# A change to a kernel

A Trainium2 kernel in raw Bass. Each change is traced through the code before it is run; then its result is given, and at the end why.

## The inputs

From the reference program:

~~~python
kernel_name = 'mk_gnn_resnorm_d2_gnn_r32_5ad928'
~~~

The reference program's inputs, by name, type and shape:

~~~text
x: float32 [3125, 256]
src: int32 [50000]
dst: int32 [50000]
L0_gnn_W1: float32 [256, 256]
L0_gnn_b1: float32 [256]
L0_gnn_W2: float32 [256, 256]
L0_gnn_b2: float32 [256]
L0_gnn_W3: float32 [256, 256]
L0_gnn_b3: float32 [256]
L1_gnn_W_self: float32 [256, 256]
L1_gnn_W_neigh: float32 [256, 256]
~~~

## The kernel

This version passes the check below. Parts that the changes do not touch are left out, as marked.

~~~python
import numpy as np
import concourse.bass as bass
from concourse import mybir
from concourse.alu_op_type import AluOpType as ALU
F32 = mybir.dt.float32
F16 = mybir.dt.float16
I32 = mybir.dt.int32
ACT = mybir.ActivationFunctionType
N = 3125
E = 50000
D = 256
TR = 125
NT = N // TR
HB = D // 128
WIN = 20
NW = -(-N // WIN)
AC = NW * WIN
GE = 256
NG = -(-E // GE)
GK = -(-NG // 128)
GL = NG - 128 * (GK - 1)
ELAST = E - GE * (NG - 1)
NS = NW + NG - 1
AHEAD = 3
RING = AHEAD + 1
NSP = NS + RING
UNROLL = 8
assert NS % UNROLL == 0 and E % 128 < 256 and GK == 2
NOWHERE = 40000
ROUND = 1.5 * 2 ** 23
CT = 4
CW = CT * TR
NC = 1 + (NT - 1) // CT
TOPK = 32
GONE = -3.0e38
def chunk(i):
    if isinstance(i, int) and i < 2:
        return (1, CT) if i == 0 else (0, 1)
    return CT * i - (CT - 1), CT
def first_of(i):
    if isinstance(i, int) and i < 2:
        return CT * i
    return CT * i - (CT - 1)
def gnn(nc, x, src, dst, w1, b1, w2, b2, w3, b3, wself, wneigh, out):
    def sb(name, shape, dt):
        return nc.alloc_sbuf_tensor(name, shape, dt).ap()
    def sem(name):
        return nc.alloc_semaphore(name)
    xparts_dram = [nc.dram_tensor(f"xparts{l}", (NT, TR, 2 * D), F16, kind="Internal").ap() for l in range(3)]
    base_dram = nc.dram_tensor("base", (NT, TR, D), F32, kind="Internal").ap()
    AT = sb("AT", [128, NT * AC], F16)
    X = sb("X", [128, NT * 2 * D], F16)
    S = sb("S", [128, 14 * D], F32)
    W = sb("W", [128, HB, 2 * D], F32)
    W3 = sb("W3", [128, HB, D], F32)
    DG = sb("DG", [128, CT * TR], F32)
    B12 = sb("B12", [128, 2, D], F32)
    B3 = sb("B3", [128, D], F32)
    ident = sb("ident", [128, 128], F32)
    ident16 = sb("ident16", [128, TR], F16)
    zero16 = sb("zero16", [128, TR], F16)
    one16 = sb("one16", [128, 1], F16)
    one32 = sb("one32", [128, 1], F32)
    tabs = sb("tabs", [128, 8, NT], F32)
    deg, dinv, sdeg, rdeg, rneigh = (tabs[0:TR, i, :] for i in range(5))
    mhalf = tabs[0:TR, 5, :]
    phalf = tabs[0:TR, 6, :]
    steps_off = sb("steps_off", [1, NS], I32)
    stats = sb("stats", [128, CT, 6], F32)
    mv = sb("mv", [128, CT, 2], F32)
    rstd = sb("rstd", [128, CT], F32)
    top8 = sb("top8", [128, TOPK // 8, 8], F32)
    ATt = AT.rearrange("p (t c) -> p t c", t=NT)
    Xt = X.rearrange("p (t a d) -> p t a d", t=NT, a=2)
    St = S.rearrange("p (k d) -> p k d", d=D)
# ... lines 76 to 89 left out
    KEYS = NT * WIN
# ... lines 91 to 119 left out
    P = nc.alloc_psum_tensor("P", [128, 8, 512], F32).ap()
# ... lines 121 to 124 left out
    s_dc = sem("dve_constants_ready")
    s_v = sem("dve_step_done")
    s_p = sem("pool_step_done")
    s_zero = sem("at_zeroed")
# ... lines 129 to 136 left out
    s_diag = sem("self_loops_added")
# ... lines 138 to 146 left out
    s_aev = sem("chunk_evacuated")
# ... lines 148 to 155 left out
    s_used = sem("operand_tiles_used")
# ... lines 157 to 163 left out
    s_tc = sem("x1_transpose_copied")
    s_hh = sem("self_and_neighbour_ready")
    s_hn = sem("neighbour_copied")
    s_bs = sem("base_ready")
    s_bst = [sem(f"base_stored{i}") for i in range(2)]
    s_sp = sem("sparse_ready")
    s_wn = sem("neighbour_weights_loaded")
    s_nd = sem("self_loops_removed")
    s_topk = sem("topk_step_done")
    s_out = [sem(f"out_stored{i}") for i in range(2)]
    def edge_rows(a, k):
        n = 128 if k == 0 else GL - 1
        return a[128 * k * GE:(128 * k + n) * GE].rearrange("(g e) -> g e", e=GE), n
    def parts_rows(l, t0, nt):
        return xparts_dram[l][bass.ds(t0, nt), :, :].rearrange("t p e -> p t e")
    def tile_rows(a, t0, nt):
        return a[bass.ds(t0, nt), :, :].rearrange("t p d -> p t d")
# ... lines 181 to 185 left out
    NXG = -(-NT // 4)
    def chunks(eng, step):
        for i in range(3):
            step(i, i)
        with eng.Fori(0, (NC - 3) // 2) as turn:
            step(2 * turn + 3, 3)
            step(2 * turn + 4, 4)
    def slot2(k, j):
        return (first_of(k) + j) % 2
    def ring_slots(k, nt):
        return St[0:TR, 4 * (k % 2):4 * (k % 2) + nt, :]
    def ring_tile(k, j):
        return St[0:TR, 4 * (k % 2) + j, :]
    last_parts = [St[0:TR, 8 + r, :].bitcast(F16).rearrange("p (a d) -> p a d", a=2) for r in range(2)]
    neigh_row = St[0:TR, 10, :]
    neigh_left = St[0:TR, 11, :]
    sparse_row = St[0:TR, 12, :]
    x1T = [DG[:, r * 2 * TR:(r + 1) * 2 * TR].rearrange("p (h n) -> p h n", h=2) for r in range(2)]
    def agg_bank(li, h):
        return P[:, 2 * (li % 2) + h, :]
    with nc.Block() as block:
        @block.sync
        def _(sp):
            for q, a in ((0, src), (1, dst)):
                rows, n = edge_rows(a, 0)
                sp.dma_start(ints[0:n, q, 0, :], rows).then_inc(s_edges, 16)
            sp.wait_ge(s_dc, 1)
            for q, a in ((0, src), (1, dst)):
                rows, n = edge_rows(a, 1)
# ... lines 215 to 224 left out
            for a, dest in ((b1, B12[:, 0, :]), (b2, B12[:, 1, :]), (b3, B3[:, :])):
                sp.dma_start(dest, a.rearrange("(o d) -> o d", o=1).broadcast_to([128, D])).then_inc(s_wts, 16)
            sp.wait_ge(s_add, NS + 1)
            for g in range(NXG):
                nt = min(4, NT - 4 * g)
                if g >= 2:
                    sp.wait_ge(s_x1, 4 * (g - 1))
                sp.dma_start(St[0:TR, 4 * (g % 2):4 * (g % 2) + nt, :],
                             tile_rows(x_t, 4 * g, nt)).then_inc(s_xl[g % 2], 16)
            def reload(l):
                for q in range(NC):
                    t0, nt = (0, 1) if q == 0 else (4 * q - 3, CT)
                    i = {0: 1, 1: 0}.get(q, q)
                    if l < 2:
                        sp.wait_ge(s_st, 16 * (NC * l + max(i + 1, 2 if q < 2 else 0)))
                    else:
                        done = first_of(i) + nt
                        sp.wait_ge(s_st3[0], 16 * ((done + 1) // 2))
                        sp.wait_ge(s_st3[1], 16 * (done // 2))
                    sp.wait_ge(s_used, NC * NC * l + NC * (NC - 1) + q + 1)
                    sp.dma_start(Xt[0:TR, t0:t0 + nt, :, :].rearrange("p t a d -> p t (a d)"),
                                 parts_rows(l, t0, nt)).then_inc(s_re[q], 16)
            for l in range(2):
                for i in range(NC):
                    t0, nt = chunk(i)
                    sp.wait_ge(s_ph, NT * l + first_of(i) + nt)
                    sp.wait_ge(s_pl, NT * l + first_of(i) + nt)
                    sp.dma_start(parts_rows(l, t0, nt),
                                 parts_out[0:TR, 0:nt, :, :].rearrange("p j a d -> p j (a d)")).then_inc(s_st, 16)
                    if l == 0 and i == NC - 1:
                        sp.wait_ge(s_wx, NC)
                        for a, dest in ((wself, W[:, :, 0:D]), (wneigh, W[:, :, D:2 * D])):
                            sp.dma_start(dest, a.rearrange("(h p) d -> p h d", p=128)).then_inc(s_wn, 16)
                reload(l)
            def load_ring(i, rows):
                t0, nt = chunk(i)
                sp.dma_start(ring_slots(i, nt), tile_rows(rows, t0, nt)).then_inc(s_xr[i % 2], 16)
            sp.wait_ge(s_wx, 2 * NC)
            load_ring(0, x_t)
            load_ring(1, x_t)
            for i in range(NC):
                t0, nt = chunk(i)
                for j in range(nt):
                    o = first_of(i) + j
                    sp.wait_ge(s_bs, o + 1)
                    sp.dma_start(tile_rows(base_dram, t0 + j, 1), ring_slots(i, nt)[:, j:j + 1, :]
                                 ).then_inc(s_bst[i % 2], 16)
                    sp.wait_ge(s_ph, 2 * NT + o + 1)
                    sp.wait_ge(s_pl, 2 * NT + o + 1)
                    sp.dma_start(parts_rows(2, t0 + j, 1), last_parts[o % 2].rearrange("p a d -> p (a d)")
                                 .unsqueeze(1)).then_inc(s_st3[o % 2], 16)
                if i + 2 < NC:
                    sp.wait_ge(s_bst[i % 2], 16 * sum(chunk(c)[1] for c in range(i % 2, i + 1, 2)))
                    load_ring(i + 2, x_t)
            reload(2)
            for r in range(2):
                sp.wait_ge(s_bst[r], 16 * sum(chunk(c)[1] for c in range(r, NC, 2)))
            load_ring(0, base_dram)
            load_ring(1, base_dram)
            for i in range(NC):
                t0, nt = chunk(i)
                sp.wait_ge(s_ln, NT + first_of(i) + nt)
                sp.dma_start(tile_rows(out_t, t0, nt), ring_slots(i, nt)).then_inc(s_out[i % 2], 16)
                if i + 2 < NC:
# ... lines 289 to 293 left out
        def _(pool):
            done = [0]
            def link(ins):
                done[0] += 1
                ins.then_inc(s_p, 1)
                pool.wait_ge(s_p, done[0])
            link(pool.memset(ident[:, :], 0.0))
            link(pool.affine_select(out=ident[:, :], in_=ident[:, :], compare_op=ALU.not_equal, fill=1.0,
                                    base=0, pattern=[[-1, 128]], channel_multiplier=1))
            link(pool.iota(iota_s, pattern=[[1, NS]], base=0, channel_multiplier=0,
                           allow_small_or_imprecise_dtypes=True))
            link(pool.iota(gidx, pattern=[[128, 2]], base=0, channel_multiplier=1,
                           allow_small_or_imprecise_dtypes=True))
            link(pool.iota(iota_key, pattern=[[1, KEYS]], base=1, channel_multiplier=0,
                           allow_small_or_imprecise_dtypes=True))
            pool.iota(iota_lo, pattern=[[1, 128]], base=0, channel_multiplier=0,
                      allow_small_or_imprecise_dtypes=True).then_inc(s_pc, 1)
            half = NT * AC // 4
            pool.memset(AT[:, 0:2 * half].bitcast(F32), 0.0).then_inc(s_zero, 1)
            pool.wait_ge(s_tab, 1)
            pool.sem_inc(s_lo, 1)
            with pool.Fori(0, NS // UNROLL) as turn:
                s = turn * UNROLL
                pool.wait_ge(s_lo, s + 1)
                pool.nop(nofuse=True)
                pool.tensor_copy(turn_lo, steptab[:, 1, :, bass.ds(s, UNROLL)]).then_inc(s_turn, 1)
                pool.wait_ge(s_turn, turn + 1)
                for u in range(UNROLL):
                    pool.wait_ge(s_key, s + u + 1)
                    pool.nop(nofuse=True)
                    for h in range(2):
                        last = pool.tensor_scalar(lohot[:, u % RING, h, 0:TR], iota_lo[:, 0:TR],
                                                  turn_lo[:, h, u:u + 1], None, ALU.is_equal)
                    last.then_inc(s_lo, 1)
            pool.wait_ge(s_degc, 1)
            link(pool.tensor_tensor(dinv, deg, mhalf, ALU.pow))
            pool.tensor_tensor(sdeg, deg, phalf, ALU.pow).then_inc(s_pow, 1)
            def finish_rstd(k, li, nt):
                pool.wait_ge(s_mv, li + 1)
                pool.nop(nofuse=True)
                pool.tensor_scalar(rstd[0:TR, 0:nt], mv[0:TR, 0:nt, 1], 1e-5, None, ALU.add).then_inc(s_p, 1)
                pool.wait_ge(s_p, done[0] + 1 + li)
                pool.tensor_tensor(rstd[0:TR, 0:nt], rstd[0:TR, 0:nt], mhalf[:, 0:nt], ALU.pow).then_inc(s_rs, 1)
            def layer3(i, k):
                t0, nt = chunk(i)
                if k == 0:
                    pool.wait_ge(s_wts, 16 * 6)
                pool.wait_ge(s_xr[k % 2], 8 * (i + 2 - k % 2))
                pool.tensor_tensor(ring_slots(k, nt), ring_slots(k, nt),
                                   B3[0:TR, :].unsqueeze(1).broadcast_to([TR, nt, D]), ALU.add).then_inc(s_xb, 1)
                finish_rstd(k, i, nt)
                for j in range(nt):
                    o = first_of(i) + j
                    pool.wait_ge(s_ph, 2 * NT + o + 1)
                    pool.tensor_tensor(last_parts[slot2(k, j)][:, 1, :], sparse_row,
                                       last_parts[slot2(k, j)][:, 0, :], ALU.subtract).then_inc(s_pl, 1)
            chunks(pool, layer3)
            def layer4(i, k):
                finish_rstd(k, NC + i, chunk(i)[1])
            chunks(pool, layer4)
        @block.scalar
        def _(act):
            with act.Fori(0, NS // UNROLL) as turn:
                s = turn * UNROLL
                for u in range(UNROLL):
                    act.wait_ge(s_cnt, s + u + 1)
                    act.activation(counted[0:TR, u % RING, :], P[0:TR, u % RING, 0:KEYS], ACT.Copy).then_inc(s_cp, 1)
            for c in range(NXG):
                n = min(CW, N - CW * c)
                act.wait_ge(s_drow, c + 1)
                act.activation(S[0:1, 8 * D + 512 * (c % 2):8 * D + 512 * (c % 2) + n], P[0:1, c % 2, 0:n],
                               ACT.Copy).then_inc(s_dcp, 1)
            act.wait_ge(s_rd, 1)
            for t in range(NT):
                act.wait_ge(s_xl[t // 4 % 2], 16 * (t // 8 + 1))
                act.activation(Xt[0:TR, t, 0, :], St[0:TR, t % 8, :], ACT.Copy,
                               scale=dinv[:, t:t + 1]).then_inc(s_xh, 1)
            def high_parts(i, k, l):
                t0, nt = chunk(i)
                act.wait_ge(s_wx, NC * l + i + 1)
                if l or k:
                    act.wait_ge(s_st, 16 * (NC * l + i))
                for j in range(nt):
                    act.activation(parts_out[0:TR, j, 0, :], P[0:TR, 6 + j // 2, (j % 2) * D:(j % 2 + 1) * D],
                                   ACT.Copy, scale=rdeg[:, bass.ds(t0 + j, 1)]).then_inc(s_ph, 1)
            def layer1(i, k):
                t0, nt = chunk(i)
                act.wait_ge(s_used, NC * (i + 1))
                if k:
                    act.wait_ge(s_w1, i)
                act.activation(aggT[:, :, 0:nt * TR], P[:, 2 * (k % 2):2 * (k % 2) + 2, 0:nt * TR],
                               ACT.Copy).then_inc(s_aev, 1)
                high_parts(i, k, 0)
            chunks(act, layer1)
            chunks(act, lambda i, k: high_parts(i, k, 1))
            def layer3(i, k):
                nt = chunk(i)[1]
                def copy_transposed(j):
                    o = first_of(i) + j
                    act.wait_ge(s_tr, o + 1)
                    act.activation(x1T[slot2(k, j)], P[:, 4 + slot2(k, j), 0:2 * TR]
                                   .rearrange("p (h n) -> p h n", h=2), ACT.Copy).then_inc(s_tc, 1)
                copy_transposed(0)
                for j in range(nt):
                    o = first_of(i) + j
                    act.wait_ge(s_bs, o + 1)
                    if k or j:
                        act.wait_ge(s_sp, o)
                    act.activation(neigh_row, P[0:TR, 6 + slot2(k, j), D:2 * D], ACT.Copy).then_inc(s_hn, 1)
                    if j + 1 < nt:
                        copy_transposed(j + 1)
                    act.wait_ge(s_sp, o + 1)
                    if k >= 3:
                        act.wait_ge(s_st3[slot2(k, j)], 8 * (o - slot2(k, j)))
                    elif o >= 2:
                        act.wait_ge(s_st3[o % 2], 16 * (o // 2))
                    act.activation(last_parts[slot2(k, j)][:, 0, :], sparse_row, ACT.Copy).then_inc(s_ph, 1)
            chunks(act, layer3)
        @block.vector
        def _(dve):
            done = [0]
            def link(ins):
                done[0] += 1
                ins.then_inc(s_v, 1)
                dve.wait_ge(s_v, done[0])
            dve.memset(ints[0:GL, 0, 1, :], 0)
            link(dve.memset(ints[0:GL, 1, 1, :], NOWHERE))
            dve.memset(lastd[0:1, 0:1], 0)
            dve.memset(mhalf, -0.5)
            dve.memset(phalf, 0.5)
            dve.memset(zero16[:, :], 0.0)
            dve.memset(one16[:, :], 1.0)
            dve.memset(one32[:, :], 1.0).then_inc(s_dc, 1)
            quarter = NT * AC // 4
            dve.memset(steptab[:, :, :, NS:NSP], 0.0)
            dve.memset(AT[:, 2 * quarter:4 * quarter].bitcast(F32), 0.0).then_inc(s_zero, 1)
            dve.wait_ge(s_edges, 16 * 6)
            dve.wait_ge(s_prev, 32)
            dve.wait_ge(s_pc, 1)
            srcf, dstf = flts[:, 0, :, :], flts[:, 1, :, :]
            for k, n in ((0, 128), (1, GL)):
                dve.tensor_copy(srcf[0:n, k, :], ints[0:n, 0, k, :])
# ... lines 436 to 454 left out
                link(dve.scalar_tensor_tensor(gprev[0:n, k:k + 1], gprev[0:n, k:k + 1], -1.0,
                                              gidx[0:n, k:k + 1], ALU.add, ALU.add))
                link(dve.tensor_scalar(tmpk[0:n, :], iota_s[0:n, :], gprev[0:n, k:k + 1], None, ALU.is_gt))
                link(dve.scalar_tensor_tensor(grouphot[0:n, k, :], iota_s[0:n, :], gend[0:n, k:k + 1],
                                              tmpk[0:n, :], ALU.is_le, ALU.mult))
                dve.tensor_scalar(gcol16[0:n, k, :], iota_s[0:n, 0:128], 0.0, gidx[0:n, k:k + 1],
                                  ALU.mult, ALU.add).then_inc(s_v, 1)
                done[0] += 1
            dve.tensor_copy(ident16[:, :], ident[:, 0:TR]).then_inc(s_diag, 1)
            dve.wait_ge(s_sel, 1)
            link(dve.scalar_tensor_tensor(bstep, P[:, 6, 0:NS], -1.0, iota_s, ALU.mult, ALU.add))
            link(dve.tensor_scalar(steps_off[0:1, :], bstep[0:1, :], float(WIN), None, ALU.mult))
            for h in range(2):
                link(dve.tensor_tensor(tmpk, bstep, P[:, 4 + h, 0:NS], ALU.is_equal))
                link(dve.scalar_tensor_tensor(steptab[:, 0, h, 0:NS], P[:, h, 0:NS], 1.0, tmpk,
# ... lines 470 to 472 left out
            def keyhots(s, slot):
                for h in range(2):
                    last = dve.tensor_scalar(keyhot[:, slot, h, :], iota_key,
                                             steptab[:, 0, h, bass.ds(s, 1)], None, ALU.is_equal)
                last.then_inc(s_key, 1)
            for s in range(AHEAD):
                keyhots(s, s)
            dve.wait_ge(s_zero, 2)
            dve.sem_inc(s_add, 1)
            with dve.Fori(0, NS // UNROLL) as turn:
# ... lines 483 to 487 left out
                for u in range(UNROLL):
                    keyhots(s + u + AHEAD, (u + AHEAD) % RING)
                    dve.wait_ge(s_cp, s + u + 1)
                    dve.wait_ge(s_add, s + u + 1)
                    place = ATt[0:TR, :, bass.ds(cols[u], WIN)]
                    dve.tensor_tensor(place, place, counted[0:TR, u % RING, :]
                                      .rearrange("p (t c) -> p t c", c=WIN), ALU.add).then_inc(s_add, 1)
            def diagonal(op, s_done):
                step = AC + TR
                d = AT[0:TR, 0:(NT - 1) * step].rearrange("p (t c) -> p t c", c=step)[:, :, 0:TR]
                dve.tensor_tensor(d, d, ident16[0:TR, :].unsqueeze(1).broadcast_to([TR, NT - 1, TR]), op)
                d = AT[0:TR, (NT - 1) * step:(NT - 1) * step + TR]
                dve.tensor_tensor(d, d, ident16[0:TR, :], op).then_inc(s_done, 1)
            dve.wait_ge(s_add, NS + 1)
            diagonal(ALU.add, s_diag)
            dve.wait_ge(s_dcol, 1)
            link(dve.tensor_copy(deg, P[0:TR, 2, 0:NT]))
            dve.sem_inc(s_degc, 1)
            link(dve.reciprocal(rdeg, deg))
            link(dve.tensor_scalar(rneigh, deg, -1.0, 1.0, ALU.add, ALU.max))
            link(dve.reciprocal(rneigh, rneigh))
            dve.wait_ge(s_pow, 1)
            dve.sem_inc(s_rd, 1)
            for t in range(NT):
                dve.wait_ge(s_xh, t + 1)
                dve.scalar_tensor_tensor(Xt[0:TR, t, 1, :], St[0:TR, t % 8, :], dinv[:, t:t + 1],
                                         Xt[0:TR, t, 0, :], ALU.mult, ALU.subtract).then_inc(s_x1, 1)
            def diagonals(i):
                t0, nt = chunk(i)
                for j in range(nt):
                    last = dve.tensor_scalar(DGt[0:TR, j, :], ident[0:TR, 0:TR], sdeg[:, bass.ds(t0 + j, 1)],
                                             None, ALU.mult)
                last.then_inc(s_dg, 1)
            def low_parts(i, l):
                t0, nt = chunk(i)
                for j in range(nt):
                    if j % 2 == 0:
                        dve.wait_ge(s_ph, NT * l + first_of(i) + min(j + 2, nt))
                    dve.scalar_tensor_tensor(parts_out[0:TR, j, 1, :],
                                             P[0:TR, 6 + j // 2, (j % 2) * D:(j % 2 + 1) * D],
                                             rdeg[:, bass.ds(t0 + j, 1)], parts_out[0:TR, j, 0, :],
                                             ALU.mult, ALU.subtract).then_inc(s_pl, 1)
            def layer1(i, k):
                nt = chunk(i)[1]
                if k:
                    dve.wait_ge(s_w1, i)
                diagonals(i)
                dve.wait_ge(s_w1, i + 1)
                if k:
                    dve.wait_ge(s_wx, i)
                dve.tensor_scalar(hT[:, :, 0:nt * TR], P[:, 4:6, 0:nt * TR], 0.0, None, ALU.max).then_inc(s_h, 1)
                low_parts(i, 0)
            chunks(dve, layer1)
            def layer2(i, k):
                nt = chunk(i)[1]
                if k:
                    dve.wait_ge(s_used, NC * (NC + i))
                diagonals(i)
                dve.wait_ge(s_used, NC * (NC + i + 1))
                dve.wait_ge(s_wx, NC + i)
                b = 2 * ((NC + k) % 2)
                dve.tensor_scalar(hT[:, :, 0:nt * TR], P[:, b:b + 2, 0:nt * TR], 0.0, None, ALU.max
                                  ).then_inc(s_h, 1)
                low_parts(i, 1)
            chunks(dve, layer2)
            def normalise(i, k, li, bank, scale, count):
                t0, nt = chunk(i)
                base = done[0]
                for j in range(nt):
                    last = dve.scalar_tensor_tensor(ring_tile(k, j),
                                                    P[0:TR, bank + j // 2, (j % 2) * D:(j % 2 + 1) * D],
                                                    scale[:, bass.ds(t0 + j, 1)], ring_tile(k, j),
                                                    ALU.mult, ALU.add)
                last.then_inc(s_aev, 1)
                dve.wait_ge(s_aev, NC + li + 1)
                for j in range(nt):
                    last = dve.bn_stats(stats[0:TR, j, :], ring_tile(k, j))
                last.then_inc(s_v, 1)
                dve.wait_ge(s_v, base + li + 1)
                dve.nop(nofuse=True)
                for j in range(nt):
                    last = dve.bn_aggr(mv[0:TR, j, :], stats[0:TR, j, :])
                last.then_inc(s_mv, 1)
                dve.wait_ge(s_rs, li + 1)
                dve.wait_ge(s_mv, li + 1)
                for j in range(nt):
                    dve.tensor_scalar(ring_tile(k, j), ring_tile(k, j), mv[0:TR, j, 0:1], rstd[0:TR, j:j + 1],
                                      ALU.subtract, ALU.mult).then_inc(s_ln, 1)
            rounds = TOPK // 8
            s_top = s_topk
            def layer3(i, k):
                t0, nt = chunk(i)
                dve.wait_ge(s_used, NC * (2 * NC + i + 1))
                dve.wait_ge(s_xb, i + 1)
                normalise(i, k, i, 2 * ((2 * NC + k) % 2), dinv, 0)
                for j in range(nt):
                    o = first_of(i) + j
                    dve.wait_ge(s_hh, o + 1)
                    dve.tensor_tensor(ring_tile(k, j), ring_tile(k, j), P[0:TR, 6 + slot2(k, j), 0:D], ALU.add
                                      ).then_inc(s_bs, 1)
                    dve.wait_ge(s_hn, o + 1)
                    dve.nop(nofuse=True)
                    n = (2 * rounds) * o
                    row = neigh_row
                    for r in range(rounds):
                        dve.max(top8[0:TR, r, :], row).then_inc(s_top, 1)
                        dve.wait_ge(s_top, n + 2 * r + 1)
                        dve.nop(nofuse=True)
                        dve.match_replace(neigh_left, top8[0:TR, r, :], row, GONE).then_inc(s_top, 1)
                        dve.wait_ge(s_top, n + 2 * r + 2)
                        dve.nop(nofuse=True)
                        row = neigh_left
                    dve.wait_ge(s_pl, 2 * NT + o)
                    dve.scalar_tensor_tensor(sparse_row, neigh_left, GONE, neigh_row, ALU.is_le, ALU.mult
                                             ).then_inc(s_sp, 1)
            chunks(dve, layer3)
            dve.wait_ge(s_used, NC * (3 * NC))
            diagonal(ALU.subtract, s_nd)
            def layer4(i, k):
                dve.wait_ge(s_used, NC * (3 * NC + i + 1))
                dve.wait_ge(s_xr[k % 2], 16 * (4 - k % 2) + 8 * (i + 2 - k % 2))
                normalise(i, k, NC + i, 2 * ((3 * NC + k) % 2), rneigh, NT)
            chunks(dve, layer4)
        @block.tensor
        def _(pe):
            pe.wait_ge(s_diag, 1)
            blocks = ((0, 128), (1, GL))
            for q in range(3):
# ... lines 616 to 623 left out
            with pe.Fori(0, NS // UNROLL) as turn:
                s = turn * UNROLL
                for u in range(UNROLL):
# ... lines 627 to 631 left out
                    last.then_inc(s_cnt, 1)
            pe.wait_ge(s_diag, 2)
            for c in range(NXG):
                n = min(CW, N - CW * c)
# ... lines 636 to 647 left out
            def agg_group(k, l, t0, nt, tile, n, first, final):
                if first and l >= 2:
                    for j in range(0, nt, 2):
                        w = min(2, nt - j) * D
                        pe.matmul(P[0:TR, 2 * (k % 2) + j // 2, 0:w], zero16[0:TR, :], AT[0:TR, 0:w],
                                  start=True, stop=False)
                for u in range(n):
                    t = tile + u
                    if l < 2:
                        rhs = AT[0:TR, bass.ds(t * AC + t0 * TR, nt * TR)]
                        for h in range(2):
                            for a in range(2):
                                lhs = X[0:TR, bass.ds(t * 2 * D + a * D + h * 128, 128)]
                                last = pe.matmul(P[:, 2 * (k % 2) + h, 0:nt * TR], lhs, rhs,
                                                 start=first and u == 0 and a == 0,
                                                 stop=final and u == n - 1 and a == 1)
                    else:
                        for j in range(nt):
                            lhs = AT[0:TR, bass.ds(t * AC + (t0 + j) * TR, TR)]
                            for a in range(2):
                                rhs = X[0:TR, bass.ds(t * 2 * D + a * D, D)]
                                last = pe.matmul(P[0:TR, 2 * (k % 2) + j // 2, (j % 2) * D:(j % 2 + 1) * D],
                                                 lhs, rhs, start=False,
                                                 stop=final and u == n - 1 and a == 1
                                                 and (j % 2 == 1 or j == nt - 1))
                return last
            def aggregate(i, k, l, between):
                t0, nt = chunk(i)
                kk = NC * l + k
                for q in range(NC):
                    if k == 0 and l == 0:
                        pe.wait_ge(s_x1, 4 * q + 1)
                    elif k == 0:
                        pe.wait_ge(s_re[q], 16 * l)
                    last = agg_group(kk, l, t0, nt, 0 if q == 0 else 4 * q - 3, 1 if q == 0 else CT,
                                     q == 0, q == NC - 1)
                    last.then_inc(s_used, 1)
                    between(q)
            def diag_bias(bank, l, nt):
                for h in range(2):
                    for j in range(nt):
                        pe.matmul(P[:, bank + h, j * TR:(j + 1) * TR], B12[0:TR, l, 128 * h:128 * h + 128],
                                  DGt[0:TR, j, :], start=False, stop=False)
            def apply_w1(i):
                t0, nt = chunk(i)
                pe.wait_ge(s_aev, i + 1)
                pe.wait_ge(s_dg, i + 1)
                for kt in range(2):
                    for h in range(2):
                        last = pe.matmul(P[:, 4 + h, 0:nt * TR], W[:, kt, 128 * h:128 * h + 128],
                                         aggT[:, kt, 0:nt * TR], start=kt == 0, stop=kt == 1)
                    if kt == 0:
                        diag_bias(4, 0, nt)
                last.then_inc(s_w1, 1)
            def next_operand(i, l):
                nt = chunk(i)[1]
                pe.wait_ge(s_h, NC * l + i + 1)
                if not (isinstance(i, int) and i == 0 and l == 0):
                    pe.wait_ge(s_pl, NT * l + first_of(i))
                for j in range(nt):
                    for kt in range(2):
                        w = W[:, kt, D:2 * D] if l == 0 else W3[:, kt, :]
                        last = pe.matmul(P[0:TR, 6 + j // 2, (j % 2) * D:(j % 2 + 1) * D],
                                         hT[:, kt, j * TR:(j + 1) * TR], w, start=kt == 0, stop=kt == 1)
                last.then_inc(s_wx, 1)
            pe.wait_ge(s_wts, 16 * 6)
            def layer1(i, k):
                def between(q):
                    if k and q == 2:
                        apply_w1(i - 1)
                    if k and q == 5:
                        next_operand(i - 1, 0)
                if k >= 2:
                    pe.wait_ge(s_aev, i - 1)
                aggregate(i, k, 0, between)
            chunks(pe, layer1)
            apply_w1(NC - 1)
            next_operand(NC - 1, 0)
            def layer2(i, k):
                def between(q):
                    if k and q == 3:
                        next_operand(i - 1, 1)
                    if q == 5:
                        pe.wait_ge(s_dg, NC + i + 1)
                        diag_bias(2 * ((NC + k) % 2), 1, chunk(i)[1])
                pe.wait_ge(*((s_aev, 6 + i) if k < 2 else (s_h, NC + i - 1)))
                aggregate(i, k, 1, between)
            chunks(pe, layer2)
            next_operand(NC - 1, 1)
            def transpose_x1(i, k, j):
                o = first_of(i) + j
                pe.wait_ge(s_ln, o + 1)
                if k or j >= 2:
                    pe.wait_ge(s_tc, o - 1)
                for h in range(2):
                    last = pe.transpose(P[:, 4 + slot2(k, j), h * TR:(h + 1) * TR],
                                        ring_tile(k, j)[:, 128 * h:128 * h + 128], ident[0:TR, 0:TR])
                last.then_inc(s_tr, 1)
            def self_and_neighbour(i, k, j):
                o = first_of(i) + j
                pe.wait_ge(s_tc, o + 1)
                if k or j >= 2:
                    pe.wait_ge(s_bs, o - 1)
                    pe.wait_ge(s_hn, o - 1)
                for h in range(2):
                    last = pe.matmul(P[0:TR, 6 + slot2(k, j), :], x1T[slot2(k, j)][:, h, :], W[:, h, :],
                                     start=h == 0, stop=h == 1)
                last.then_inc(s_hh, 1)
            def tile_work(i, k, q):
                nt = chunk(i)[1]
                if 1 <= q <= nt:
                    transpose_x1(i, k, q - 1)
                if 2 <= q <= nt + 1:
                    self_and_neighbour(i, k, q - 2)
            def layer3(i, k):
                pe.wait_ge(*((s_h, 2 * NC - 1 + i) if k < 2 else (s_aev, NC + i - 1)))
                prev = {1: 0, 2: 1, 3: 2, 4: 3}
                aggregate(i, k, 2, (lambda q: tile_work(i - 1, prev[k], q)) if k else (lambda q: None))
            pe.wait_ge(s_wn, 32)
            chunks(pe, layer3)
            for q in range(1, CT + 2):
                tile_work(NC - 1, 4, q)
            pe.wait_ge(s_nd, 1)
            def layer4(i, k):
                pe.wait_ge(s_aev, 2 * NC + i - 1)
                aggregate(i, k, 3, lambda q: None)
            chunks(pe, layer4)
def kernel(x, src, dst, L0_gnn_W1, L0_gnn_b1, L0_gnn_W2, L0_gnn_b2, L0_gnn_W3, L0_gnn_b3, L1_gnn_W_self,
           L1_gnn_W_neigh):
    import concourse.bacc as bacc
    from concourse.bass_utils import run_bass_kernel_spmd as run
    nc = bacc.Bacc("TRN2", target_bir_lowering=False, num_devices=1)
    arrays, args = {}, []
    given = [("x", x), ("src", src), ("dst", dst), ("w1", L0_gnn_W1), ("b1", L0_gnn_b1), ("w2", L0_gnn_W2),
             ("b2", L0_gnn_b2), ("w3", L0_gnn_W3), ("b3", L0_gnn_b3), ("wself", L1_gnn_W_self),
             ("wneigh", L1_gnn_W_neigh)]
    for name, a in given:
        a = np.ascontiguousarray(a)
        arrays[f"in_{name}"] = a
        args.append(nc.dram_tensor(f"in_{name}", a.shape, mybir.dt.from_np(a.dtype), kind="ExternalInput").ap())
    args.append(nc.dram_tensor("out", (N, D), F32, kind="ExternalOutput").ap())
    gnn(nc, *args)
    r = run(nc, [arrays], core_ids=[0])
    return r.results[0]["out"]
~~~

## The check

Each version is built for the chip and then run in the instruction-level simulator with its race detector on. The run must end, and the outputs must be finite and agree with the reference within bounds. A version can fail by a data race, a semaphore race, a deadlock, NaN or inf, wrong values, a read of memory that it has not written, or a refusal by the build. The simulator fills memory that was never written with NaN and refuses most reads of bytes that still belong to an earlier tile.

## Change 1, to the kernel above

~~~diff
--- before.py
+++ after.py
@@ -32,6 +32,7 @@
 CW = CT * TR
 NC = 1 + (NT - 1) // CT
 TOPK = 32
+ZERO_SPLIT = NT * AC // 20 * 8
 GONE = -3.0e38
 def chunk(i):
     if isinstance(i, int) and i < 2:
@@ -59,7 +60,9 @@
     ident = sb("ident", [128, 128], F32)
     ident16 = sb("ident16", [128, TR], F16)
     zero16 = sb("zero16", [128, TR], F16)
+    minus16 = sb("minus16", [128, TR], F16)
     one16 = sb("one16", [128, 1], F16)
+    zero32 = sb("zero32", [128, 1], F32)
     one32 = sb("one32", [128, 1], F32)
     tabs = sb("tabs", [128, 8, NT], F32)
     deg, dinv, sdeg, rdeg, rneigh = (tabs[0:TR, i, :] for i in range(5))
@@ -168,7 +171,6 @@
     s_bst = [sem(f"base_stored{i}") for i in range(2)]
     s_sp = sem("sparse_ready")
     s_wn = sem("neighbour_weights_loaded")
-    s_nd = sem("self_loops_removed")
     s_topk = sem("topk_step_done")
     s_out = [sem(f"out_stored{i}") for i in range(2)]
     def edge_rows(a, k):
@@ -197,7 +199,7 @@
     def ring_tile(k, j):
         return St[0:TR, 4 * (k % 2) + j, :]
     last_parts = [St[0:TR, 8 + r, :].bitcast(F16).rearrange("p (a d) -> p a d", a=2) for r in range(2)]
-    neigh_row = St[0:TR, 10, :]
+    neigh_row = [St[0:TR, 10, :], St[0:TR, 13, :]]
     neigh_left = St[0:TR, 11, :]
     sparse_row = St[0:TR, 12, :]
     x1T = [DG[:, r * 2 * TR:(r + 1) * 2 * TR].rearrange("p (h n) -> p h n", h=2) for r in range(2)]
@@ -231,8 +233,8 @@
                     sp.wait_ge(s_x1, 4 * (g - 1))
                 sp.dma_start(St[0:TR, 4 * (g % 2):4 * (g % 2) + nt, :],
                              tile_rows(x_t, 4 * g, nt)).then_inc(s_xl[g % 2], 16)
-            def reload(l):
-                for q in range(NC):
+            def reload(l, groups):
+                for q in groups:
                     t0, nt = (0, 1) if q == 0 else (4 * q - 3, CT)
                     i = {0: 1, 1: 0}.get(q, q)
                     if l < 2:
@@ -247,6 +249,8 @@
             for l in range(2):
                 for i in range(NC):
                     t0, nt = chunk(i)
+                    if i == NC - 1:
+                        reload(l, range(NC - 1))
                     sp.wait_ge(s_ph, NT * l + first_of(i) + nt)
                     sp.wait_ge(s_pl, NT * l + first_of(i) + nt)
                     sp.dma_start(parts_rows(l, t0, nt),
@@ -255,7 +259,7 @@
                         sp.wait_ge(s_wx, NC)
                         for a, dest in ((wself, W[:, :, 0:D]), (wneigh, W[:, :, D:2 * D])):
                             sp.dma_start(dest, a.rearrange("(h p) d -> p h d", p=128)).then_inc(s_wn, 16)
-                reload(l)
+                reload(l, [NC - 1])
             def load_ring(i, rows):
                 t0, nt = chunk(i)
                 sp.dma_start(ring_slots(i, nt), tile_rows(rows, t0, nt)).then_inc(s_xr[i % 2], 16)
@@ -264,6 +268,8 @@
             load_ring(1, x_t)
             for i in range(NC):
                 t0, nt = chunk(i)
+                if i == NC - 1:
+                    reload(2, range(NC - 1))
                 for j in range(nt):
                     o = first_of(i) + j
                     sp.wait_ge(s_bs, o + 1)
@@ -276,7 +282,7 @@
                 if i + 2 < NC:
                     sp.wait_ge(s_bst[i % 2], 16 * sum(chunk(c)[1] for c in range(i % 2, i + 1, 2)))
                     load_ring(i + 2, x_t)
-            reload(2)
+            reload(2, [NC - 1])
             for r in range(2):
                 sp.wait_ge(s_bst[r], 16 * sum(chunk(c)[1] for c in range(r, NC, 2)))
             load_ring(0, base_dram)
@@ -308,8 +314,7 @@
                            allow_small_or_imprecise_dtypes=True))
             pool.iota(iota_lo, pattern=[[1, 128]], base=0, channel_multiplier=0,
                       allow_small_or_imprecise_dtypes=True).then_inc(s_pc, 1)
-            half = NT * AC // 4
-            pool.memset(AT[:, 0:2 * half].bitcast(F32), 0.0).then_inc(s_zero, 1)
+            pool.memset(AT[:, 0:ZERO_SPLIT].bitcast(F32), 0.0).then_inc(s_zero, 1)
             pool.wait_ge(s_tab, 1)
             pool.sem_inc(s_lo, 1)
             with pool.Fori(0, NS // UNROLL) as turn:
@@ -353,6 +358,10 @@
             chunks(pool, layer4)
         @block.scalar
         def _(act):
+            act.wait_ge(s_dc, 1)
+            n = (NT * AC - ZERO_SPLIT) // 2
+            act.activation(AT[:, ZERO_SPLIT:].bitcast(F32), zero32[:, :].broadcast_to([128, n]), ACT.Copy
+                           ).then_inc(s_zero, 1)
             with act.Fori(0, NS // UNROLL) as turn:
                 s = turn * UNROLL
                 for u in range(UNROLL):
@@ -393,21 +402,30 @@
                     act.wait_ge(s_tr, o + 1)
                     act.activation(x1T[slot2(k, j)], P[:, 4 + slot2(k, j), 0:2 * TR]
                                    .rearrange("p (h n) -> p h n", h=2), ACT.Copy).then_inc(s_tc, 1)
-                copy_transposed(0)
-                for j in range(nt):
+                def copy_neighbour(j):
                     o = first_of(i) + j
                     act.wait_ge(s_bs, o + 1)
-                    if k or j:
-                        act.wait_ge(s_sp, o)
-                    act.activation(neigh_row, P[0:TR, 6 + slot2(k, j), D:2 * D], ACT.Copy).then_inc(s_hn, 1)
-                    if j + 1 < nt:
-                        copy_transposed(j + 1)
+                    if k or j >= 2:
+                        act.wait_ge(s_sp, o - 1)
+                    act.activation(neigh_row[slot2(k, j)], P[0:TR, 6 + slot2(k, j), D:2 * D], ACT.Copy
+                                   ).then_inc(s_hn, 1)
+                def high_part(j):
+                    o = first_of(i) + j
                     act.wait_ge(s_sp, o + 1)
                     if k >= 3:
                         act.wait_ge(s_st3[slot2(k, j)], 8 * (o - slot2(k, j)))
                     elif o >= 2:
                         act.wait_ge(s_st3[o % 2], 16 * (o // 2))
                     act.activation(last_parts[slot2(k, j)][:, 0, :], sparse_row, ACT.Copy).then_inc(s_ph, 1)
+                for j in range(min(2, nt)):
+                    copy_transposed(j)
+                for j in range(nt + 2):
+                    if j < nt:
+                        copy_neighbour(j)
+                    if j + 2 < nt:
+                        copy_transposed(j + 2)
+                    if j >= 1 and j - 1 < nt:
+                        high_part(j - 1)
             chunks(act, layer3)
         @block.vector
         def _(dve):
@@ -423,10 +441,9 @@
             dve.memset(phalf, 0.5)
             dve.memset(zero16[:, :], 0.0)
             dve.memset(one16[:, :], 1.0)
+            dve.memset(zero32[:, :], 0.0)
             dve.memset(one32[:, :], 1.0).then_inc(s_dc, 1)
-            quarter = NT * AC // 4
             dve.memset(steptab[:, :, :, NS:NSP], 0.0)
-            dve.memset(AT[:, 2 * quarter:4 * quarter].bitcast(F32), 0.0).then_inc(s_zero, 1)
             dve.wait_ge(s_edges, 16 * 6)
             dve.wait_ge(s_prev, 32)
             dve.wait_ge(s_pc, 1)
@@ -460,6 +477,7 @@
                 dve.tensor_scalar(gcol16[0:n, k, :], iota_s[0:n, 0:128], 0.0, gidx[0:n, k:k + 1],
                                   ALU.mult, ALU.add).then_inc(s_v, 1)
                 done[0] += 1
+            dve.tensor_scalar(minus16[:, :], ident[:, 0:TR], -1.0, None, ALU.mult)
             dve.tensor_copy(ident16[:, :], ident[:, 0:TR]).then_inc(s_diag, 1)
             dve.wait_ge(s_sel, 1)
             link(dve.scalar_tensor_tensor(bstep, P[:, 6, 0:NS], -1.0, iota_s, ALU.mult, ALU.add))
@@ -492,14 +510,12 @@
                     place = ATt[0:TR, :, bass.ds(cols[u], WIN)]
                     dve.tensor_tensor(place, place, counted[0:TR, u % RING, :]
                                       .rearrange("p (t c) -> p t c", c=WIN), ALU.add).then_inc(s_add, 1)
-            def diagonal(op, s_done):
-                step = AC + TR
-                d = AT[0:TR, 0:(NT - 1) * step].rearrange("p (t c) -> p t c", c=step)[:, :, 0:TR]
-                dve.tensor_tensor(d, d, ident16[0:TR, :].unsqueeze(1).broadcast_to([TR, NT - 1, TR]), op)
-                d = AT[0:TR, (NT - 1) * step:(NT - 1) * step + TR]
-                dve.tensor_tensor(d, d, ident16[0:TR, :], op).then_inc(s_done, 1)
             dve.wait_ge(s_add, NS + 1)
-            diagonal(ALU.add, s_diag)
+            step = AC + TR
+            d = AT[0:TR, 0:(NT - 1) * step].rearrange("p (t c) -> p t c", c=step)[:, :, 0:TR]
+            dve.tensor_tensor(d, d, ident16[0:TR, :].unsqueeze(1).broadcast_to([TR, NT - 1, TR]), ALU.add)
+            d = AT[0:TR, (NT - 1) * step:(NT - 1) * step + TR]
+            dve.tensor_tensor(d, d, ident16[0:TR, :], ALU.add).then_inc(s_diag, 1)
             dve.wait_ge(s_dcol, 1)
             link(dve.tensor_copy(deg, P[0:TR, 2, 0:NT]))
             dve.sem_inc(s_degc, 1)
@@ -574,35 +590,36 @@
                     dve.tensor_scalar(ring_tile(k, j), ring_tile(k, j), mv[0:TR, j, 0:1], rstd[0:TR, j:j + 1],
                                       ALU.subtract, ALU.mult).then_inc(s_ln, 1)
             rounds = TOPK // 8
-            s_top = s_topk
             def layer3(i, k):
                 t0, nt = chunk(i)
                 dve.wait_ge(s_used, NC * (2 * NC + i + 1))
                 dve.wait_ge(s_xb, i + 1)
                 normalise(i, k, i, 2 * ((2 * NC + k) % 2), dinv, 0)
-                for j in range(nt):
-                    o = first_of(i) + j
-                    dve.wait_ge(s_hh, o + 1)
+                def base(j):
+                    dve.wait_ge(s_hh, first_of(i) + j + 1)
                     dve.tensor_tensor(ring_tile(k, j), ring_tile(k, j), P[0:TR, 6 + slot2(k, j), 0:D], ALU.add
                                       ).then_inc(s_bs, 1)
+                base(0)
+                for j in range(nt):
+                    o = first_of(i) + j
+                    if j + 1 < nt:
+                        base(j + 1)
                     dve.wait_ge(s_hn, o + 1)
                     dve.nop(nofuse=True)
                     n = (2 * rounds) * o
-                    row = neigh_row
+                    row = neigh_row[slot2(k, j)]
                     for r in range(rounds):
-                        dve.max(top8[0:TR, r, :], row).then_inc(s_top, 1)
-                        dve.wait_ge(s_top, n + 2 * r + 1)
+                        dve.max(top8[0:TR, r, :], row).then_inc(s_topk, 1)
+                        dve.wait_ge(s_topk, n + 2 * r + 1)
                         dve.nop(nofuse=True)
-                        dve.match_replace(neigh_left, top8[0:TR, r, :], row, GONE).then_inc(s_top, 1)
-                        dve.wait_ge(s_top, n + 2 * r + 2)
+                        dve.match_replace(neigh_left, top8[0:TR, r, :], row, GONE).then_inc(s_topk, 1)
+                        dve.wait_ge(s_topk, n + 2 * r + 2)
                         dve.nop(nofuse=True)
                         row = neigh_left
                     dve.wait_ge(s_pl, 2 * NT + o)
-                    dve.scalar_tensor_tensor(sparse_row, neigh_left, GONE, neigh_row, ALU.is_le, ALU.mult
-                                             ).then_inc(s_sp, 1)
+                    dve.scalar_tensor_tensor(sparse_row, neigh_left, GONE, neigh_row[slot2(k, j)], ALU.is_le,
+                                             ALU.mult).then_inc(s_sp, 1)
             chunks(dve, layer3)
-            dve.wait_ge(s_used, NC * (3 * NC))
-            diagonal(ALU.subtract, s_nd)
             def layer4(i, k):
                 dve.wait_ge(s_used, NC * (3 * NC + i + 1))
                 dve.wait_ge(s_xr[k % 2], 16 * (4 - k % 2) + 8 * (i + 2 - k % 2))
@@ -679,6 +696,12 @@
                         pe.wait_ge(s_x1, 4 * q + 1)
                     elif k == 0:
                         pe.wait_ge(s_re[q], 16 * l)
+                    if l == 3 and q == NC - 1:
+                        for j in range(nt):
+                            for a in range(2):
+                                pe.matmul(P[0:TR, 2 * (kk % 2) + j // 2, (j % 2) * D:(j % 2 + 1) * D],
+                                          minus16[0:TR, :], X[0:TR, bass.ds((t0 + j) * 2 * D + a * D, D)],
+                                          start=False, stop=False)
                     last = agg_group(kk, l, t0, nt, 0 if q == 0 else 4 * q - 3, 1 if q == 0 else CT,
                                      q == 0, q == NC - 1)
                     last.then_inc(s_used, 1)
@@ -711,6 +734,8 @@
                                          hT[:, kt, j * TR:(j + 1) * TR], w, start=kt == 0, stop=kt == 1)
                 last.then_inc(s_wx, 1)
             pe.wait_ge(s_wts, 16 * 6)
+            def before(i, k):
+                return (i - 1, k - 1) if k else (NC - 1, NC - 1)
             def layer1(i, k):
                 def between(q):
                     if k and q == 2:
@@ -720,20 +745,17 @@
                 if k >= 2:
                     pe.wait_ge(s_aev, i - 1)
                 aggregate(i, k, 0, between)
-            chunks(pe, layer1)
-            apply_w1(NC - 1)
-            next_operand(NC - 1, 0)
             def layer2(i, k):
                 def between(q):
-                    if k and q == 3:
-                        next_operand(i - 1, 1)
+                    if k == 0 and q == 0:
+                        apply_w1(NC - 1)
+                    if q == 3:
+                        next_operand(before(i, k)[0], 1 if k else 0)
                     if q == 5:
                         pe.wait_ge(s_dg, NC + i + 1)
                         diag_bias(2 * ((NC + k) % 2), 1, chunk(i)[1])
                 pe.wait_ge(*((s_aev, 6 + i) if k < 2 else (s_h, NC + i - 1)))
                 aggregate(i, k, 1, between)
-            chunks(pe, layer2)
-            next_operand(NC - 1, 1)
             def transpose_x1(i, k, j):
                 o = first_of(i) + j
                 pe.wait_ge(s_ln, o + 1)
@@ -755,22 +777,30 @@
                 last.then_inc(s_hh, 1)
             def tile_work(i, k, q):
                 nt = chunk(i)[1]
-                if 1 <= q <= nt:
-                    transpose_x1(i, k, q - 1)
-                if 2 <= q <= nt + 1:
-                    self_and_neighbour(i, k, q - 2)
+                for j in range(nt):
+                    if q == max(2, j + 1):
+                        transpose_x1(i, k, j)
+                    if q == j + 3:
+                        self_and_neighbour(i, k, j)
             def layer3(i, k):
+                def between(q):
+                    if k == 0 and q == 3:
+                        next_operand(NC - 1, 1)
+                    if k:
+                        tile_work(i - 1, k - 1, q)
+                    if k == 0 and q == 3:
+                        pe.wait_ge(s_wn, 32)
                 pe.wait_ge(*((s_h, 2 * NC - 1 + i) if k < 2 else (s_aev, NC + i - 1)))
-                prev = {1: 0, 2: 1, 3: 2, 4: 3}
-                aggregate(i, k, 2, (lambda q: tile_work(i - 1, prev[k], q)) if k else (lambda q: None))
-            pe.wait_ge(s_wn, 32)
+                aggregate(i, k, 2, between)
+            def layer4(i, k):
+                def between(q):
+                    if k == 0:
+                        tile_work(NC - 1, 4, q)
+                pe.wait_ge(s_aev, 2 * NC + i - 1)
+                aggregate(i, k, 3, between)
+            chunks(pe, layer1)
+            chunks(pe, layer2)
             chunks(pe, layer3)
-            for q in range(1, CT + 2):
-                tile_work(NC - 1, 4, q)
-            pe.wait_ge(s_nd, 1)
-            def layer4(i, k):
-                pe.wait_ge(s_aev, 2 * NC + i - 1)
-                aggregate(i, k, 3, lambda q: None)
             chunks(pe, layer4)
 def kernel(x, src, dst, L0_gnn_W1, L0_gnn_b1, L0_gnn_W2, L0_gnn_b2, L0_gnn_W3, L0_gnn_b3, L1_gnn_W_self,
            L1_gnn_W_neigh):
~~~

### Trace

1. Hunks in order.
 - `ZERO_SPLIT` and the AT zeroing: Pool takes `AT[:, 0:ZERO_SPLIT]`, ScalarE the rest from `zero32`; the DVE memset goes.
 - New SBUF tiles `minus16` and `zero32`; `s_nd` removed.
 - `neigh_row` becomes two rows, S slots 10 and 13.
 - `reload(l, groups)`: groups 0..NC-2 move ahead of the last chunk's store, group NC-1 stays after it, for l = 0, 1, 2.
 - ScalarE layer 3: transposed copies run two tiles ahead, `high_part` one behind.
 - DVE: `minus16` written; subtracting diagonal removed with its `s_used` wait; `base(j+1)` moves before top-k of tile j.
 - PE: `minus16` matmuls in layer 4; the tails of layers 1, 2 and 3 move into the first chunk of the next layer; `tile_work` gets a new schedule.

2. Constants. NT = 25 and CT = 4, so NC = 1 + 24 // 4 = 7, and q runs 0..6. Chunks 0..6 have first_of 0, 4, 5, 9, 13, 17, 21; chunk 1 has one tile, the others four. AC = 157 * 20 = 3140, NT*AC = 78500.

3. Zeroing. ZERO_SPLIT = 3925 * 8 = 31400, leaving 47100 fp16, which is 23550 fp32, equal to `n`. Both starts are 4-byte aligned. `zero32` is written before `one32`, whose increment of `s_dc` ScalarE awaits. `s_zero` still totals 2 before `s_add` starts. The ScalarE free size is under its 64K limit. No fault here.

4. `minus16`. Is it written before PE reads it? DVE writes it just before `ident16`, whose `s_diag` increment PE awaits at the start; DVE is a strict FIFO, and the read is in layer 4, ordered after many later DVE waits. The matmul is fp16 by fp16, [125,125] by [125,256], into the open group's columns with `start=False`. It sits at q == 6, after `s_re[6]`; tiles of the other groups were awaited at q = 0..5 of k = 0. Its X operands are therefore loaded, provided that wait is met.

5. Layer 1 into layer 2. PE layer 2, k = 0: `s_aev >= 6`, banks 2 and 3 (kk = 7), last evacuated from chunk 5. Group 0 needs `s_re[0] >= 16`; the early reload needs `s_st` up to 96 and `s_used` up to 48, all produced in layer 1. After group 0, `apply_w1(6)`; after group 3, `next_operand(6, 0)` raises `s_wx` to 7. ScalarE and DVE then make the last parts, SP stores chunk 6 and reloads group 6. Group 6's wait comes at q = 6, three groups after `next_operand`. The cycle is open. At q = 5, `s_dg >= 8` needs DVE past `low_parts(6, 0)`, which also follows q = 3.

6. Layer 2 into layer 3. `next_operand(NC - 1, 1)` is at q = 3 of k = 0; it needs `s_h >= 14`, given once `s_used >= 98`. Store 6 and reload of group 6 follow, ahead of q = 6. `s_wn` was issued by SP in l = 0. Banks 6 and 7 are free for `self_and_neighbour` at k = 1, since group 6 waited for a reload that follows `s_ph` and `s_pl` at 50.

7. Layer 3 pipelining inside a chunk. `tile_work` with nt = 4: transposes of j = 0, 1 at q = 2, j = 2 at q = 3, j = 3 at q = 4; `self_and_neighbour` at q = j + 3, so 3, 4, 5, 6. For chunk 2 (first 5): self(2) needs `s_hn >= 6`, from `copy_neighbour(0)`, and `s_tc >= 8`, from `copy_transposed(2)` right after it; both rest on `s_bs >= 6`, which base(0) gives after self(0). Self(3) needs `s_tc >= 9`, which follows `copy_neighbour(1)`. Sparse row for j = 1 needs `s_pl >= 56`, so `high_part(0)`, which follows `copy_transposed(3)`, whose transpose is at q = 4. No cycle within layer 3, where groups at k >= 1 wait on no reload.

8. Could `neigh_row` be overwritten early? Tile o writes row o % 2 after `s_sp >= o - 1`, which counts tile o - 2's sparse op, the last reader of that row. For chunk 1, o = 4 waits for 3. x1T is guarded likewise: `copy_transposed(j + 2)` follows `copy_neighbour(j)`, which waited `s_bs`, hence `s_hh`. ScalarE's read of bank 6 + slot waits for DVE's read of it; base(j+1) uses the other bank. The Trainium skill's PSUM page makes two engines in one bank and quadrant a collision; these waits keep them apart. Any earlier tenants of slot 13 would be in left-out lines.

9. Layer 3 into layer 4, last chunk. PE layer 4, k = 0 waits `s_aev >= 13`, given by chunk 5's normalise; banks 2 and 3, kk = 21. Groups 0..5 await `s_re[q] >= 48`. SP's `reload(2, range(6))` needs `s_st3` up to `done = 17 + 4 = 21` and `s_used` up to 98 + 42 + 6 = 146, all from layer 3. Those arrive.
 Then `between(q)` runs `tile_work(NC - 1, 4, q)`: transposes of tiles 21, 22 at q = 2, self(21) at q = 3, self(22) at q = 4, self(23) at q = 5. When does self(24) run? j = 3 gives `q == j + 3 == 6`, so after group 6, because `aggregate` does the wait, the matmuls, the increment, then `between(q)`.

10. What does group 6 wait for? `elif k == 0: pe.wait_ge(s_re[q], 16 * l)`, that is `s_re[6] >= 48`. The third increment comes from `reload(2, [NC - 1])`, which SP issues after its whole chunk loop. In that loop, at i = 6, j = 3, SP stands at `sp.wait_ge(s_bs, o + 1)` with o = 24, so 25. The reload itself also asks `done = 21 + 4 = 25`, `s_st3[0] >= 16 * 13`, the store of tile 24.
 `s_bs` reaches 25 only by DVE base(3), which waits `s_hh >= 25`. The 25th `s_hh` increment is self(24), behind group 6 in PE's program. PE waits for SP, SP for DVE, DVE for PE.

11. Can anything break the cycle? `s_re[6]` has 16 per reload, and two reloads (l = 0, 1) precede, so it stands at 32. No other printed line increments `s_hh`. DVE is stuck in base(3) before top-k of tile 23, so ScalarE and Pool stop too. In the old code `tile_work(NC - 1, 4, q)` ran in full before layer 4, so the wait was met.

12. Weighing. The zeroing, `minus16`, double row and first two moved tails close on printed waits. The third tail, shifted by one group through `q == j + 3`, places the last `self_and_neighbour` behind the reload that needs its result. This holds on every schedule, with values 32 against 48 on `s_re[6]`. The forecast is a hang in layer 4's first chunk, with no earlier certain fault found.

Verdict before the run: it deadlocks (chance of passing: 3 in 100).

### Result

The version deadlocked.

~~~text
DeadlockException: Deadlock detected!
simulate(): machine quiescent with 42 timeline(s) still parked — deadlock:
  core 0 I-1107: parked on SemWait { wait: SyncWait { sync_type: semaphore, id: 155, ant_name: Some("base_ready"), wait_mode: sem_ge_reg, wait_value: None, wait_reg: Some("Activation_tmp_1089") }, receive_overhead_ns: 4 }
  core 0 I-2662: parked on SemWait { wait: SyncWait { sync_type: semaphore, id: 153, ant_name: Some("self_and_neighbour_ready"), wait_mode: sem_ge_reg, wait_value: None, wait_reg: Some("DVE_tmp_2659") }, receive_overhead_ns: 7 }
  core 0 I-322: parked on SemWait { wait: SyncWait { sync_type: semaphore, id: 132, ant_name: Some("high_parts_ready"), wait_mode: sem_ge_imm, wait_value: Some(74), wait_reg: None }, receive_overhead_ns: 0 }
  core 0 I-562: parked on SemWait { wait: SyncWait { sync_type: semaphore, id: 132, ant_name: Some("high_parts_ready"), wait_mode: sem_ge_reg, wait_value: None, wait_reg: Some("Pool_tmp_559") }, receive_overhead_ns: 35 }
  core 0 I-7569: parked on SemWait { wait: SyncWait { sync_type: semaphore, id: 144, ant_name: Some("operand_reloaded6"), wait_mode: sem_ge_imm, wait_value: Some(48), wait_reg: None }, receive_overhead_ns: 29 }
[cut]
~~~

## Trying a fix

Steps 9 and 10 found it: I-7569 is PE at `operand_reloaded6`, 48. I-322 corrects step 10: SP stands a tile earlier, at `high_parts_ready` 74 (tile 23). The message is cut. Self(24) must precede group 6; advancing only this tail by one group suffices.

~~~diff
--- before.py
+++ after.py
@@ -796,5 +796,5 @@
                 def between(q):
                     if k == 0:
-                        tile_work(NC - 1, 4, q)
+                        tile_work(NC - 1, 4, q + 1)
                 pe.wait_ge(s_aev, 2 * NC + i - 1)
                 aggregate(i, k, 3, between)
~~~

Transposes now start after group 1 and the last `self_and_neighbour` follows group 5, before the wait for `s_re[6]`. Groups 0 to 5 need only the early reload, which asks for 21 stored tiles and `s_used` 146, so no new cycle appears. The order of the tail and its semaphore counts stay the same. What remains is a fault the hang hid, such as an earlier tenant of S slot 13 in left-out lines. Chance of passing: 85 in 100.

The patched version passed the check.

The run passed: the cycle is gone, and no fault that it had hidden showed in the simulator (the patched version was not run on a chip). The patch cures the fault by moving the tail ahead of the wait; no wait is added or dropped. It gives up one group of slack before the first transposes. The forecast's risk over slot 13 rested on left-out lines. The other hunks were not tested alone.

## Why change 1 failed

Each engine's program stops at its wait, so work that a wait needs through other engines has to come before that wait in the same program. The rule comes from the code; the Trainium skill's page on debugging hangs lists unsatisfiable waits as a cause. Before the change, the whole tail ran ahead of layer 4, so none of layer 4's reload waits (`s_re[q] >= 48`) preceded it. A chip would likely hang too, since the cycle is of semaphore waits.

The trace in hindsight. Steps 9 to 11 decided it. One detail in step 10 is false: "SP stands at `sp.wait_ge(s_bs, o + 1)` with o = 24, so 25". SP stops at j = 2, as the try says, and step 11's own remark that DVE stops before tile 23's top-k implies that. The cycle still closes, but through ScalarE: SP waits for `high_part(2)`, which stands behind `copy_neighbour(3)`, and that waits for DVE's `base(3)`. The passing run of the patched version supports steps 3 to 8 in the simulator. Whether S slot 13 had earlier tenants rested on left-out lines, and that run met no fault there.

To carry over. When work is moved later in an engine's program, as here into a loop's callback, check for each wait that now comes before it whether that wait depends on the moved work through the other engines.
